# A change to a kernel

A Trainium2 kernel in raw Bass. Each change is traced through the code before it is run; then its result is given, and at the end why.

## The inputs

The reference program's inputs, by name, type and shape:

~~~text
x: float32 [8, 64, 512]
ctx_1024: float32 [8, 1601, 512]
mask_BxS2_bk0: bool [8, 1601]
L0_xattn_kv_gate: float32 []
L0_xattn_gamma_media: float32 [512]
L0_xattn_beta_media: float32 [512]
L0_xattn_gamma_lat: float32 [512]
L0_xattn_beta_lat: float32 [512]
L0_xattn_Wq: float32 [512, 512]
L0_xattn_Wk: float32 [512, 512]
L0_xattn_Wv: float32 [512, 512]
L0_xattn_Wout: float32 [512, 512]
L0_ffn_shared_w1: float32 [2048, 512]
L0_ffn_shared_w2: float32 [512, 2048]
L0_ffn_experts_w1: float32 [8, 2048, 512]
L0_ffn_experts_w2: float32 [8, 512, 2048]
L0_ffn_gate_w: float32 [8, 512]
~~~

## The kernel

This version passes the check below. Parts that the changes do not touch are left out, as marked.

~~~python
from contextlib import ExitStack
import concourse.bass as bass
from concourse import mybir
F32 = mybir.dt.float32
F16 = mybir.dt.float16
U8 = mybir.dt.uint8
U32 = mybir.dt.uint32
I32 = mybir.dt.int32
ALU = mybir.AluOpType
ACT = mybir.ActivationFunctionType
AX = mybir.AxisListType
P = 128
EPS = 1e-5
WEIGHT_SCALE = 256.0
UNSCALE = 1.0 / WEIGHT_SCALE
MASKED = -1e30
LOWEST = -3.0e38
def perceiver_kernel(nc, x, ctx_in, mask, kv_gate, gamma_media, beta_media, gamma_media_cols, gamma_lat, beta_lat,
                     wq, wk_t, wv, wout, w1, w2, gate_w_t, kv_latents, out):
    B, NQ, D = x.shape
    F = ctx_in.shape[1]
    HEADS = 8
    DH = D // HEADS
    DT = D // P
    TOK = B * NQ
    TT = TOK // P
    HQ_TILES = HEADS * NQ // P
    SCALE = float(DH) ** -0.5
    FULL = F // P
    REM = F - FULL * P
    MT = FULL + 1
    KT = MT + 1
    LAT = MT
    KEYS = F + NQ
    CHUNKS = 4
    CH = 416
    LAST = KEYS - (CHUNKS - 1) * CH
    LAST_MEDIA = LAST - NQ
    assert LAST <= 512 and FULL == 12 and DT == 4 and HQ_TILES == 4 and TT == 4
    es = ExitStack()
    first_half = ExitStack()
    with es:
        def keep(name, shape, dt):
            return es.enter_context(nc.sbuf_tensor(name, shape, dt))
        def sb(name, shape, dt):
            return first_half.enter_context(nc.sbuf_tensor(name, shape, dt))
        def sem(name):
            return es.enter_context(nc.semaphore(name))
        xres = keep("residual", [P, TT, D], F32)
        oT = [keep("heads_t_hi", [P, HQ_TILES, TOK], F16), keep("heads_t_lo", [P, HQ_TILES, TOK], F16)]
        ident = keep("ident", [P, P], F32)
        E = gate_w_t.shape[2]
        wo = [keep("wout_hi", [P, DT, D], F16), keep("wout_lo", [P, DT, D], F16)]
        gw = [keep("gate_w_hi", [P, DT, E], F16), keep("gate_w_lo", [P, DT, E], F16)]
        wo_f = sb("wout_f32", [P, DT, D], F32)
        gw_f = sb("gate_w_f32", [P, DT, E], F32)
# ... lines 57 to 65 stand in the diff
        qnow = [sb("q_now_hi", [P, HQ_TILES, P], F16), sb("q_now_lo", [P, HQ_TILES, P], F16)]
        mask_u8 = sb("mask_u8", [P, F], U8)
        mask_f = sb("mask_bias", [P, F], F32)
        gm_bc = sb("gamma_media_bc", [P, D], F32)
        bm_bc = sb("beta_media_bc", [P, D], F32)
        gm_col = sb("gamma_media_col", [P, DT], F32)
        gate_c = sb("kv_gate_col", [P, 1], F32)
        usb = sb("u_rows", [P, 2, D], F32)
        uT = [sb("u_cols_hi", [P, DT, P], F16), sb("u_cols_lo", [P, DT, P], F16)]
        stats = sb("stats", [P, MT, 6], F32)
        mv = sb("mean_var", [P, MT, 2], F32)
        rstd = sb("rstd", [P, MT], F32)
        half = sb("minus_half", [P, MT], F32)
        masked = sb("masked_bias", [P, 1], F32)
        bk = sb("beta_wk", [P, DT], F32)
        bkh = [sb("beta_wk_hi", [P, DT], F16), sb("beta_wk_lo", [P, DT], F16)]
        qb_all = sb("q_beta_all", [P, B * HQ_TILES], F32)
        qb_now = sb("q_beta_now", [P, HQ_TILES], F32)
# ... lines 84 to 86 left out
        unorm = sb("u_norm", [P, 4], F32)
        spare = sb("spare", [P, 1 + HQ_TILES * CHUNKS], F32)
        pool_spare = sb("pool_spare", [P, 1], F32)
        psim = [first_half.enter_context(nc.psum_tensor(f"p_sim{i}", [P, 512], F32)) for i in range(CHUNKS)]
        ptp = [first_half.enter_context(nc.psum_tensor(f"p_tp{i}", [P, 512], F32)) for i in range(2)]
        pum = first_half.enter_context(nc.psum_tensor("p_u_media", [P, 512], F32))
# ... lines 93 to 100 stand in the diff
        s_id, s_half, s_zero = sem("ident_ready"), sem("minus_half_ready"), sem("q_blockdiag_zeroed")
# ... lines 102 to 108 stand in the diff
        s_bk, s_qb, s_qbs = sem("beta_wk_ready"), sem("q_beta_product"), sem("q_beta_ready")
        s_wo, s_woh, s_wol = sem("wout_gate_w_loaded"), sem("wout_hi_ready"), sem("wout_lo_ready")
        s_ctx, s_mk = sem("ctx_loaded"), sem("mask_loaded")
        s_mc, s_mf = sem("mask_as_float"), sem("mask_ready")
        s_bs, s_ve, s_rd = sem("media_stats"), sem("media_var"), sem("media_rstd")
        s_norm = sem("media_normalised")
        s_nh, s_nl = sem("media_rows_hi_ready"), sem("media_rows_lo_ready")
# ... lines 116 to 134 left out
        def cells(t, last, tiles=range(KT)):
            return kept([r for k in tiles for r in AFTER[t].get(k, [])], last)
        def media_bank(t):
            return psim[3] if t == HQ_TILES - 1 else pum
        def rows(k):
            return P if k < FULL else (REM if k == FULL else NQ)
# ... lines 141 to 172 stand in the diff
            pool.dma_start(bl_bc, beta_lat.broadcast_to((P, D))).then_inc(s_aff, 16)
            pool.dma_start(gm_bc[:], gamma_media.broadcast_to((P, D))).then_inc(s_aff, 16)
# ... lines 175 to 180 stand in the diff
            pool.wait_ge(s_id, 1)
            pool.affine_select(out=ident[:], in_=ident[:], compare_op=ALU.not_equal, fill=1.0, base=0,
                               pattern=[[-1, P]], channel_multiplier=1).then_inc(s_id, 1)
            pool.wait_ge(s_half, 2)
# ... lines 185 to 190 stand in the diff
            def mask_bias(b1):
                pool.wait_ge(s_mk, b1 * 16)
                pool.tensor_tensor(pool_spare[:], masked[:], masked[:], ALU.add)
                pool.tensor_copy(mask_f[:], mask_u8[:]).then_inc(s_mc, 1)
                pool.wait_ge(s_mc, b1)
                pool.tensor_tensor(mask_f[:], mask_f[:], masked[:, 0:1].broadcast_to((P, F)), ALU.mult).then_inc(s_mf, 1)
            media_rstd(1)
            mask_bias(1)
            with pool.Fori(1, B) as b:
                media_rstd(b + 1)
                pool.wait_ge(s_sfree, CHUNKS * HQ_TILES * b)
                mask_bias(b + 1)
        @block.scalar
        def _(act):
            def split_hi(out_, in_, scale=1.0):
                return act.activation(out_, in_, ACT.Copy, scale=scale)
            act.wait_ge(s_wq, 16)
            split_hi(wqs[0], wq_f, WEIGHT_SCALE).then_inc(s_whi, 1)
            act.wait_ge(s_wk, 16)
# ... lines 210 to 215 stand in the diff
            act.wait_ge(s_zero, 1)
            for t in range(HQ_TILES):
                act.wait_ge(s_qp, t + 1)
                for i in range(2):
                    src = [*ptp, pum, pul][t][64 * i:64 * i + 64, :].rearrange("p (b n) -> p b n", n=NQ)
                    last = split_hi(qbd[0][64 * i:64 * i + 64, :, t, 64 * i:64 * i + 64], src, UNSCALE)
                last.then_inc(s_qhi, 1)
            rnd = [0]
            def take(kind, b):
                if kind[0] in "xq":
                    r = PREP.index(kind)
                    p, done = psim[r % 3], s_xhi
                    act.wait_ge(s_xp, NPREP * b + r + 1)
                else:
                    r = rnd[0]
                    rnd[0] += 1
                    p, done = ptp[r % 2], s_thi
                    act.wait_ge(s_tp, ROUNDS * b + r + 1)
                if kind[0] == "P":
                    dst = pT[kind[1] % 2][0]
                    if kind[2] < 3:
                        split_hi(dst[:, 4 * kind[2]:4 * kind[2] + 4, :], p[:].rearrange("p (k q) -> p k q", q=P)).then_inc(done, 1)
                    else:
                        split_hi(dst[0:REM, FULL, :], p[0:REM, 0:P])
                        split_hi(dst[0:NQ, LAT, :], p[0:NQ, P:2 * P]).then_inc(done, 1)
                elif kind[0] == "x":
# ... lines 242 to 245 left out
                    elif i == 12:
                        for dt in range(DT):
                            last = act.activation(xT[0][:, dt, FULL * P:F], p[:, dt * REM:(dt + 1) * REM], ACT.Copy,
                                                  scale=gm_col[:, dt:dt + 1])
                        last.then_inc(done, 1)
                    else:
                        split_hi(xT[0][:, :, F:KEYS], p[:].rearrange("p (t q) -> p t q", t=DT)[:, :, 0:NQ]).then_inc(done, 1)
                elif kind[0] == "q":
                    split_hi(qp[0][:, kind[1], :], p[:], UNSCALE).then_inc(done, 1)
                elif kind[0] == "U":
                    split_hi(uT[0][:], p[:].rearrange("p (t q) -> p t q", t=DT)).then_inc(done, 1)
# ... lines 257 to 261 left out
            def exponentials(t, b):
                act.wait_ge(s_rm, 4 * (HQ_TILES * b + t) + 4)
# ... lines 264 to 270 left out
            def row_high(b, first):
                act.wait_ge(s_norm, MT * (b + 1))
                act.wait_ge(s_ctx, 48 * (b + 1))
                if not first:
                    act.wait_ge(s_pv, HQ_TILES * b)
                for k in range(KT):
                    n = NQ if k == LAT else P
                    split_hi(xn[0][0:n, k, :], xs[0:n, k, :]).then_inc(s_nh, 1)
            def batch(b, first, last):
                row_high(b, first)
                if not first:
# ... lines 282 to 284 left out
                if not first:
# ... lines 286 to 290 left out
                if last:
                    act.wait_ge(s_wo, 32)
                    split_hi(wo[0][:], wo_f[:], WEIGHT_SCALE).then_inc(s_woh, 1)
                    split_hi(gw[0][:], gw_f[:], WEIGHT_SCALE).then_inc(s_woh, 1)
# ... lines 295 to 305 left out
            with act.Fori(1, B - 1) as b:
                batch(b, False, False)
            batch(B - 1, False, True)
            take(("U", 3), B - 1)
            take(("V", 3), B - 1)
        @block.vector
# ... lines 312 to 319 stand in the diff
                for t in range(TT):
                    last = dve.bn_stats(stats[:, t, :], src[:, t, :])
                last.then_inc(s_st, 1)
                dve.wait_ge(s_st, 3 * rep + 1)
                if rep:
                    dve.wait_ge(s_rs, 1)
# ... lines 326 to 329 left out
                dve.tensor_scalar(mv[:, 0:TT, 1], mv[:, 0:TT, 1], EPS, None, ALU.add).then_inc(s_st, 1)
                dve.wait_ge(s_rs, rep + 1)
                for t in range(TT):
                    last = dve.tensor_scalar(lat[:, t, :], src[:, t, :], mv[:, t, 0:1], rstd[:, t:t + 1], ALU.subtract, ALU.mult)
                last.then_inc(s_lr, 1)
                dve.wait_ge(s_lr, rep + 1)
            dve.wait_ge(s_aff, 96)
            for t in range(TT):
                last = dve.tensor_tensor(lat[:, t, :], lat[:, t, :], gl_bc, ALU.mult)
            last.then_inc(s_lr, 1)
# ... lines 340 to 378 stand in the diff
                    return
                last.then_inc(s_bs, 1)
                dve.wait_ge(s_bs, 2 * b1 - 1)
                dve.tensor_copy(spare[:, 0:1], stats[:, MT - 1, 0:1])
                for k in range(MT):
                    last = dve.bn_aggr(mv[:, k, :], stats[:, k, :])
                last.then_inc(s_bs, 1)
                dve.wait_ge(s_bs, 2 * b1)
                dve.tensor_scalar(mv[:, :, 1], mv[:, :, 1], EPS, None, ALU.add).then_inc(s_ve, 1)
            def queries(b):
                for h in range(2):
                    last = dve.tensor_copy(qnow[h][:], qbd[h][:, bass.ds(b, 1), :, :].rearrange("p o t q -> p (o t) q"))
                last.then_inc(s_qn, 1)
            rnd = [0]
            def take(kind, b):
                if kind[0] in "xq":
                    r = PREP.index(kind)
                    p, done = psim[r % 3], s_xfree
                    dve.wait_ge(s_xhi, NPREP * b + r + 1)
                else:
                    r = rnd[0]
                    rnd[0] += 1
                    p, done = ptp[r % 2], s_tfree
                    dve.wait_ge(s_thi, ROUNDS * b + r + 1)
                if kind[0] == "P":
                    hi, lo = pT[kind[1] % 2]
                    if kind[2] < 3:
                        s = slice(4 * kind[2], 4 * kind[2] + 4)
                        split_lo(lo[:, s, :], p[:].rearrange("p (k q) -> p k q", q=P), hi[:, s, :]).then_inc(done, 1)
                    else:
                        split_lo(lo[0:REM, FULL, :], p[0:REM, 0:P], hi[0:REM, FULL, :])
                        split_lo(lo[0:NQ, LAT, :], p[0:NQ, P:2 * P], hi[0:NQ, LAT, :]).then_inc(done, 1)
                elif kind[0] == "x":
                    i = kind[1]
                    if i < 12:
                        s = slice((i // 4) * 512, (i // 4) * 512 + 512)
                        split_lo(xT[1][:, i % 4, s], p[:], xT[0][:, i % 4, s], gm_col[:, i % 4:i % 4 + 1]).then_inc(done, 1)
                    elif i == 12:
# ... lines 417 to 420 left out
                    else:
                        split_lo(xT[1][:, :, F:KEYS], p[:].rearrange("p (t q) -> p t q", t=DT)[:, :, 0:NQ],
                                 xT[0][:, :, F:KEYS]).then_inc(done, 1)
                elif kind[0] == "q":
                    split_lo(qp[1][:, kind[1], :], p[:], qp[0][:, kind[1], :], UNSCALE).then_inc(done, 1)
                elif kind[0] == "U":
                    split_lo(uT[1][:], p[:].rearrange("p (t q) -> p t q", t=DT), uT[0][:]).then_inc(done, 1)
# ... lines 428 to 433 left out
            def chunk_max(t, c, b):
                dve.wait_ge(s_sim, CHUNKS * (HQ_TILES * b + t) + c + 1)
                dve.tensor_copy(spare[:, 1 + CHUNKS * t + c:2 + CHUNKS * t + c], psim[c][:, 0:1])
                m = LAST_MEDIA if c == CHUNKS - 1 else CH
                lo = c * CH
                ins = dve.tensor_tensor_reduce(probs[t % 2][:, lo:lo + m], psim[c][:, 0:m], mask_f[:, lo:lo + m], SCALE, LOWEST,
                                               ALU.add, ALU.max, cmax[:, t % 2, c:c + 1])
                if c == CHUNKS - 1:
                    ins = dve.tensor_scalar(probs[t % 2][:, F:KEYS], psim[c][:, m:m + NQ], SCALE, LOWEST, ALU.mult, ALU.max,
                                            accum_out=cmax[:, t % 2, 4:5])
                ins.then_inc(s_sfree, 1)
            def row_max(t, b):
                n = 4 * (HQ_TILES * b + t)
                c, m = cmax[:, t % 2, :], rmax[:, t % 2, :]
                dve.wait_ge(s_sfree, CHUNKS * (HQ_TILES * b + t) + CHUNKS)
                dve.tensor_reduce(m[:, 0:1], c[:, 0:4], AX.X, ALU.max).then_inc(s_rm, 1)
                dve.wait_ge(s_rm, n + 1)
                dve.scalar_tensor_tensor(m[:, 1:2], m[:, 0:1], qb_now[:, t:t + 1], c[:, 4:5], ALU.add, ALU.max).then_inc(s_rm, 1)
                dve.wait_ge(s_rm, n + 2)
                dve.tensor_scalar(m[:, 2:3], m[:, 1:2], -1.0, None, ALU.mult).then_inc(s_rm, 1)
                dve.tensor_tensor(m[:, 3:4], qb_now[:, t:t + 1], m[:, 1:2], ALU.subtract).then_inc(s_rm, 1)
            def attended(t, b):
                n = 6 * (HQ_TILES * b + t)
                s = rsum[:, t % 2, :]
                dve.tensor_tensor(unorm[:, 0:1], s[:, 0:1], s[:, 1:2], ALU.add).then_inc(s_u, 1)
# ... lines 459 to 461 left out
                dve.tensor_tensor(unorm[:, 2:3], unorm[:, 1:2], s[:, 0:1], ALU.mult).then_inc(s_u, 1)
                dve.wait_ge(s_pv, HQ_TILES * b + t + 1)
                dve.scalar_tensor_tensor(usb[:, 0, :], media_bank(t)[:], unorm[:, 1:2], gm_bc[:], ALU.mult, ALU.mult).then_inc(s_u, 1)
                dve.wait_ge(s_u, n + 4)
                dve.scalar_tensor_tensor(usb[:, 1, :], bm_bc[:], unorm[:, 2:3], usb[:, 0, :], ALU.mult, ALU.add).then_inc(s_u, 1)
                dve.wait_ge(s_u, n + 5)
                dve.scalar_tensor_tensor(usb[:, 0, :], pul[:], unorm[:, 1:2], usb[:, 1, :], ALU.mult, ALU.add).then_inc(s_u, 1)
            def row_low(tiles, b):
                for k in tiles:
                    n = NQ if k == LAT else P
                    dve.wait_ge(s_nh, KT * b + k + 1)
                    dve.tensor_tensor(xn[1][0:n, k, :], xs[0:n, k, :], xn[0][0:n, k, :], ALU.subtract).then_inc(s_nl, 1)
            def normalise(tiles, n):
                dve.wait_ge(s_rd, n)
# ... lines 476 to 486 stand in the diff
                dve.tensor_copy(qb_now[:], qb_all[:, bass.ds(b * HQ_TILES, HQ_TILES)]).then_inc(s_qbn, 1)
                dve.wait_ge(s_mf, b + 1)
                for c in range(CHUNKS):
                    chunk_max(0, c, b)
                    if c < 3:
# ... lines 492 to 495 left out
                if not first:
                    rnd[0] = ROUNDS - 2
                    take(("U", 3), b - 1)
                row_low(range(11, KT), b)
                chunk_max(1, 0, b)
                chunk_max(1, 1, b)
                if not first:
# ... lines 503 to 513 left out
                else:
                    dve.wait_ge(s_woh, 2)
                    for dt in range(DT):
                        split_lo(wo[1][:, dt, :], wo_f[:, dt, :], wo[0][:, dt, :], WEIGHT_SCALE)
                    split_lo(gw[1][:], gw_f[:], gw[0][:], WEIGHT_SCALE).then_inc(s_wol, 1)
                attended(0, b)
                for c in range(CHUNKS):
# ... lines 521 to 531 left out
                for c in range(CHUNKS):
                    chunk_max(3, c, b)
                    if not last and c < 2:
                        normalise(range(2 * c, 2 * c + 2), b + 2)
# ... lines 536 to 540 left out
                for r in cells(2, last):
                    take(r, b + 1 if r[0] in "xq" else b)
                    if r in NORMALISED_AFTER and not last:
                        normalise(NORMALISED_AFTER[r], b + 2)
# ... lines 545 to 547 left out
            NORMALISED_AFTER = {("P", 2, 2): range(4, 6), ("x", 0): range(6, 8), ("x", 2): range(8, 10), ("P", 2, 3): range(10, 12),
                                ("V", 1): range(12, MT)}
            batch(0, True, False)
            with dve.Fori(1, B - 1) as b:
                batch(b, False, False)
            batch(B - 1, False, True)
            attended(3, B - 1)
            take(("U", 3), B - 1)
            take(("V", 3), B - 1)
        @block.tensor
        def _(pe):
            def product(out_, lhs, rhs, first, last):
                pe.matmul(out_, lhs[0], rhs[0], start=first, stop=False)
                pe.matmul(out_, lhs[0], rhs[1], start=False, stop=False)
                return pe.matmul(out_, lhs[1], rhs[0], start=False, stop=last)
            pe.wait_ge(s_id, 2)
            pe.wait_ge(s_lat, TT)
            for dt in range(DT):
                for t in range(TT):
                    last = pe.transpose(psim[dt][:, t * P:(t + 1) * P], lat[:, t, dt * P:(dt + 1) * P], ident[:])
                last.then_inc(s_ltp, 1)
            pe.wait_ge(s_wlo, 1)
            pe.wait_ge(s_llo, DT)
            for t in range(HQ_TILES):
                for dt in range(DT):
# ... lines 573 to 585 stand in the diff
                if kind[0] in "xq":
                    r = PREP.index(kind)
                    p, done = psim[r % 3], s_xp
                    if r >= 3:
                        pe.wait_ge(s_xfree, NPREP * b + r - 2)
                    elif not (isinstance(b, int) and b == 0):
                        pe.wait_ge(s_sfree, CHUNKS * (HQ_TILES * b - 1) + r + 1)
                else:
                    r = rnd[0]
                    rnd[0] += 1
                    p, done = ptp[r % 2], s_tp
                    if not (isinstance(b, int) and b == 0 and r < 2):
                        pe.wait_ge(s_tfree, ROUNDS * b + r - 1)
                if kind[0] == "P":
                    t, g = kind[1], kind[2]
                    if g == 0:
                        pe.wait_ge(s_exp, HQ_TILES * b + t + 1)
                    tiles = range(4 * g, 4 * g + 4) if g < 3 else (FULL, LAT)
                    for i, k in enumerate(tiles):
                        n = rows(k)
                        c = k * P if k < LAT else F
                        last = pe.transpose(p[0:n, i * P:(i + 1) * P], probs[t % 2][:, c:c + n], ident[:])
                elif kind[0] == "x":
                    i = kind[1]
                    if i < 12:
                        if i % 4 == 0:
                            pe.wait_ge(s_norm, MT * b + 4 * (i // 4) + 4)
                        for j in range(4):
                            last = pe.transpose(p[:, j * P:(j + 1) * P], xs[:, (i // 4) * 4 + j, (i % 4) * P:(i % 4 + 1) * P], ident[:])
                    else:
                        k, n = (FULL, REM) if i == 12 else (LAT, P)
                        pe.wait_ge(s_norm, MT * (b + 1)) if i == 12 else pe.wait_ge(s_ctx, 48 * (b + 1))
                        for dt in range(DT):
                            last = pe.transpose(p[:, dt * n:(dt + 1) * n], xs[0:n, k, dt * P:(dt + 1) * P], ident[0:n, 0:n])
                elif kind[0] == "q":
                    dt = kind[1]
                    pe.wait_ge(s_qn, b + 1)
                    for t in range(HQ_TILES):
                        last = product(p[:, t * P:(t + 1) * P], [w[:, t, dt * P:(dt + 1) * P] for w in wk], [q[:, t, :] for q in qnow], True, True)
                elif kind[0] == "U":
                    u_round[kind[1]] = r
                    pe.wait_ge(s_u, 6 * (HQ_TILES * b + kind[1]) + 6)
                    for dt in range(DT):
# ... lines 629 to 634 stand in the diff
                last.then_inc(done, 1)
                return r
# ... lines 637 to 643 stand in the diff
                    last = product(psim[c][:, 0:n], [q[:, dt, t * P:(t + 1) * P] for q in qp],
                                   [v[:, dt, c * CH:c * CH + n] for v in xT], dt == 0, dt == DT - 1)
                last.then_inc(s_sim, 1)
            def attend(t, k, b):
                if k == 0:
                    if t == HQ_TILES - 1:
                        pe.wait_ge(s_sfree, CHUNKS * (HQ_TILES * b + t) + CHUNKS)
                    elif not (isinstance(b, int) and b == 0 and t == 0):
                        pe.wait_ge(s_u, 6 * (HQ_TILES * b + t) - 2)
                    if t == 0:
                        pe.wait_ge(s_nl, KT * (b + 1))
                if k == LAT and not (isinstance(b, int) and b == 0 and t == 0):
                    pe.wait_ge(s_u, 6 * (HQ_TILES * b + t))
                if k % 4 == 0:
                    pe.wait_ge(s_tfree, ROUNDS * b + p_rounds[t][k // 4] + 1)
                n = rows(k)
                o = pul if k == LAT else media_bank(t)
                last = product(o[:], [q[0:n, k, :] for q in pT[t % 2]], [v[0:n, k, :] for v in xn],
# ... lines 662 to 671 stand in the diff
                        attend(t, k, b)
                        for r in cells(t, last, [k]):
                            n = give(r, b + 1 if r[0] in "xq" else b)
                            if r[0] == "P":
                                p_rounds[r[1]].append(n)
                pe.wait_ge(s_xfree, NPREP * (b + 1))
                for c in range(CHUNKS):
                    scores(0, c, b)
                if not first:
                    rnd[0] = ROUNDS - 2
                    give(("U", 3), b - 1)
                for c in range(CHUNKS):
                    scores(1, c, b)
                    if c == 1:
                        if not first:
# ... lines 687 to 693 left out
                for t in (1, 2):
                    for c in range(CHUNKS):
# ... lines 696 to 702 left out
            with pe.Fori(1, B - 1) as b:
                batch(b, False, False)
            batch(B - 1, False, True)
            give(("U", 3), B - 1)
            give(("V", 3), B - 1)
        first_half.close()
        second_half(nc, es, xres, oT, ident, wo, gw, s_wol, w1, w2, out)
def second_half(nc, es, xres, oT, ident, wo, gw, s_wol, w1, w2, out):
    TT, D = xres.shape[1], xres.shape[2]
    DT = D // P
    TOK = TT * P
    NQ = P // 2
    NSETS, NJ, _, _, HC = w1.shape
# ... lines 716 to 718 left out
    def sb(name, shape, dt):
        return es.enter_context(nc.sbuf_tensor(name, shape, dt))
    def sem(name):
        return es.enter_context(nc.semaphore(name))
# ... lines 723 to 759 left out
    before = sb("before", [P, P], F16)
# ... lines 761 to 792 left out
    s_half, s_zero, s_iota = sem("minus_half2_ready"), sem("self_probs_zeroed"), sem("iota_ready")
# ... lines 794 to 805 left out
    s_wlo = [sem(f"w{k + 1}_lo_ready") for k in range(2)]
# ... lines 807 to 837 left out
    def _(sp):
        def load(s, j, first):
            sets = slice(s, s + 1) if isinstance(s, int) else bass.ds(s, 1)
            for k, w in enumerate((w1, w2)):
                if not first:
                    sp.wait_ge(s_wh[k], NJ * s + j - 1)
                    sp.wait_ge(s_wlo[k], NJ * s + j - 1)
                sp.dma_start(wst[k][j % 2][:], w[sets, j].rearrange("o p t h -> p (o t) h")).then_inc(s_wl[k][j % 2], 16)
# ... lines 846 to 850 left out
        for i in range(TT):
            sp.wait_ge(s_ye, i + 1)
            sp.dma_start(out.rearrange("b n d -> (b n) d")[i * P:(i + 1) * P, :], x2[:, i, :]).then_inc(s_out, 16)
        sp.wait_ge(s_out, 16 * TT)
    @block.gpsimd
    def _(pool):
# ... lines 857 to 866 left out
        def block_(e, k, n, parity, prefetch):
# ... lines 868 to 871 left out
            pool.tensor_tensor(slot_now[:], slot[:, :, experts].rearrange("p t o -> p (t o)"),
                               block_start[:, ks].broadcast_to((P, TT)), ALU.subtract).then_inc(s_sn, 1)
# ... lines 874 to 882 left out
    def _(act):
# ... lines 884 to 895 left out
        act.wait_ge(s_zero, 1)
# ... lines 897 to 907 left out
        def hidden(j):
            for ht in range(HT):
# ... lines 910 to 913 left out
                act.activation(hf[:, ht % 2, :], pb[4 + ht % 2][:], ACT.Silu, scale=UNSCALE).then_inc(s_hf, 1)
# ... lines 915 to 936 left out
        def block_(e, k, n, parity, prefetch):
# ... lines 938 to 941 left out
            def silu(j):
# ... lines 943 to 945 left out
                act.activation(bf[:, j % 2, :], pb[4 + j % 2][:], ACT.Silu, scale=UNSCALE).then_inc(s_bf, 1)
# ... lines 947 to 966 left out
    def _(dve):
        def low(s, j, k, parity, chunk):
            hi, lo = split_weights(parity, chunk, k)
            dve.wait_ge(s_wh[k], NJ * s + j + 1)
            for t in range(4):
                last = dve.scalar_tensor_tensor(lo[:, t, :], wst[k][j % 2][:, t, :], WEIGHT_SCALE, hi[:, t, :], ALU.mult, ALU.subtract)
            last.then_inc(s_wlo[k], 1)
        dve.memset(pbd, 0.0).then_inc(s_zero, 1)
# ... lines 975 to 982 left out
        def layernorm(src, dst, ready, n, done, make):
            for i in range(TT):
                make(i)
                dve.wait_ge(ready, i + 1)
                last = dve.bn_stats(stats[:, i, :], src[:, i, :])
# ... lines 988 to 993 left out
            dve.tensor_scalar(mv[:, :, 1], mv[:, :, 1], EPS, None, ALU.add).then_inc(s_st, 1)
            dve.wait_ge(s_rs, n + 1)
            for i in range(TT):
                dve.tensor_scalar(dst[:, i, :], src[:, i, :], mv[:, i, 0:1], rstd[:, i:i + 1],
                                  ALU.subtract, ALU.mult).then_inc(done, 1)
        def add_projected(i):
            dve.wait_ge(s_y, i + 1)
            dve.scalar_tensor_tensor(x1[:, i, :], pb[i][:], UNSCALE, xres[:, i, :], ALU.mult, ALU.add).then_inc(s_x1, 1)
        def add_attended(i):
            dve.wait_ge(s_so, i + 1)
            dve.tensor_tensor(x2[:, i, :], pb[4 + i][:], x1[:, i, :], ALU.add).then_inc(s_x2, 1)
        layernorm(x1, x2n, s_x1, 0, s_n2, add_projected)
        low(0, 0, 0, 0, 0)
        for i in range(TT):
            dve.wait_ge(s_ss, i + 1)
            for b in range(2):
                r = slice(NQ * b, NQ * b + NQ)
                last = dve.tensor_reduce(smax[r, i:i + 1], pb[i][r, r], AX.X, ALU.max, negate=True)
            last.then_inc(s_mx, 1)
# ... lines 1013 to 1019 stand in the diff
        for i in range(TT):
            c = slice(i * P, (i + 1) * P)
            dve.wait_ge(s_h3, i + 1)
            dve.tensor_tensor(x3T[1][:, :, c], pb[i][:].rearrange("p (t q) -> p t q", q=P), x3T[0][:, :, c], ALU.subtract).then_inc(s_l3, 1)
        def hidden(j):
            for ht in range(HT):
                n = HT * j + ht
                dve.wait_ge(s_hf, n + 1)
                if j >= 2:
                    dve.wait_ge(s_yp, TT * (j - 1))
# ... lines 1030 to 1040 stand in the diff
            dve.max(top[:, i, :], logits[:, i, :]).then_inc(s_g2, 1)
        for i in range(TT):
            dve.wait_ge(s_g2, i + 1)
            dve.max_index(topi[:, i, :], top[:, i, :], logits[:, i, :]).then_inc(s_g3, 1)
            dve.tensor_tensor(gate[:, i, 0:1], top[:, i, 1:2], top[:, i, 0:1], ALU.subtract).then_inc(s_gt, 1)
        dve.wait_ge(s_g3, TT)
# ... lines 1047 to 1054 left out
        dve.tensor_tensor(chosen[:], hot[0][:], hot[1][:], ALU.add).then_inc(s_rt, 1)
# ... lines 1056 to 1058 left out
        for i in range(TT):
            dve.wait_ge(s_r3h, i + 1)
            dve.tensor_tensor(x3r[1][:, i, :], x3n[:, i, :], x3r[0][:, i, :], ALU.subtract).then_inc(s_r3l, 1)
        dve.wait_ge(s_ge, 1)
        dve.tensor_scalar(gate[:, :, 2], gate[:, :, 1], 1.0, None, ALU.add).then_inc(s_g4, 1)
# ... lines 1064 to 1066 left out
        dve.tensor_tensor(gate[:, :, 2], gate[:, :, 3], gate[:, :, 1], ALU.mult).then_inc(s_g4, 1)
        dve.wait_ge(s_g4, 4)
        for i in range(TT):
            last = dve.tensor_scalar(first_gate[:, i, :], hot[0][:, i, :], gate[:, i, 3:4], None, ALU.mult)
        last.then_inc(s_g5, 1)
        dve.wait_ge(s_g5, 1)
        for i in range(TT):
            last = dve.scalar_tensor_tensor(gates[:, i, :], hot[1][:, i, :], gate[:, i, 2:3], first_gate[:, i, :], ALU.mult, ALU.add)
# ... lines 1075 to 1078 left out
        dve.tensor_tensor(gsplit[:, :, :, 1], gates[:], gsplit[:, :, :, 0], ALU.subtract).then_inc(s_g5, 1)
        low(0, 2, 0, 0, 0)
        dve.wait_ge(s_rk, 1)
        dve.scalar_tensor_tensor(rank1[:], p_t[:, 0:TT * E].rearrange("p (t e) -> p t e", e=E), 1.0, chosen[:], ALU.add, ALU.mult).then_inc(s_rt, 1)
        dve.wait_ge(s_rt, 4)
        dve.tensor_scalar(slot[:], rank1[:], -1.0, None, ALU.add).then_inc(s_rt, 1)
        counts = p_t[0:1, TT * E:(TT + 1) * E]
        dve.tensor_copy(table[0:1, 0:E], counts)
        dve.tensor_scalar(run[:, 3, PAD:], counts, P + 0.5, 1.0, ALU.is_gt, ALU.add).then_inc(s_rt, 1)
        for i, k in enumerate((2, 3)):
            dve.wait_ge(s_rt, 6 + i)
            dst = run[:, 2 if k == 2 else 0, PAD:]
            dve.scalar_tensor_tensor(dst, counts, k * P + 0.5, run[:, 3 if k == 2 else 2, PAD:], ALU.is_gt, ALU.add).then_inc(s_rt, 1)
        for i in range(3):
            a, b = i % 2, (i + 1) % 2
            dve.wait_ge(s_rt, 8 + i)
            dve.tensor_tensor(run[:, b, PAD:], run[:, a, PAD:], run[:, a, PAD - (1 << i):PAD + E - (1 << i)], ALU.add).then_inc(s_rt, 1)
# ... lines 1096 to 1107 left out
        def y_low(n):
            dve.wait_ge(s_yh, n + 1)
            dve.scalar_tensor_tensor(yb[1][:], p_y[:], gslot[:, 0:1], yb[0][:], ALU.mult, ALU.subtract).then_inc(s_yl, 1)
        def block_(e, k, n, parity, prefetch):
# ... lines 1112 to 1115 left out
            def hidden_low(j):
                dve.wait_ge(s_bhh, n * NJ + (j + 1))
                dve.tensor_tensor(bT[1][:, j, :], bf[:, j % 2, :], bT[0][:, j, :], ALU.subtract).then_inc(s_bl, 1)
# ... lines 1119 to 1136 left out
        for i in range(TT):
            dve.wait_ge(s_yp, NJ * TT + i + 1)
            dve.scalar_tensor_tensor(x2[:, i, :], pb[i][:], UNSCALE, x2[:, i, :], ALU.mult, ALU.add).then_inc(s_ye, 1)
    @block.tensor
    def _(pe):
        def product(out_, lhs, rhs, first, last):
            pe.matmul(out_, lhs[0], rhs[0], start=first, stop=False)
            pe.matmul(out_, lhs[0], rhs[1], start=False, stop=False)
            return pe.matmul(out_, lhs[1], rhs[0], start=False, stop=last)
# ... lines 1146 to 1174 left out
        def hidden(j):
            pe.wait_ge(s_wlo[0], j + 1)
# ... lines 1177 to 1184 left out
        def output(j):
            pe.wait_ge(s_wlo[1], j + 1)
# ... lines 1187 to 1222 left out
        def block_(e, k, n, parity, prefetch):
            def b_hidden(j):
                if isinstance(k, int):
                    pe.wait_ge(s_wlo[0], (e + 1) * NJ + (j + 1))
# ... lines 1227 to 1234 left out
            def b_output(j):
                if isinstance(k, int):
                    pe.wait_ge(s_wlo[1], (e + 1) * NJ + (j + 1))
# ... lines 1238 to 1266 left out
def kernel(x, ctx_1024, mask_BxS2_bk0, L0_xattn_kv_gate, L0_xattn_gamma_media, L0_xattn_beta_media, L0_xattn_gamma_lat,
# ... lines 1268 to 1274 left out
    def given(name, a):
        arrays[name] = np.ascontiguousarray(a)
        return nc.dram_tensor(name, arrays[name].shape, mybir.dt.from_np(arrays[name].dtype), kind="ExternalInput").ap()
    D = x.shape[2]
    DT = D // P
    HC = 512
    w1 = np.concatenate([np.asarray(L0_ffn_shared_w1)[None], np.asarray(L0_ffn_experts_w1)])
    w2 = np.concatenate([np.asarray(L0_ffn_shared_w2)[None], np.asarray(L0_ffn_experts_w2)])
    sets, hidden, _ = w1.shape
# ... lines 1284 to 1288 left out
    perceiver_kernel(
        nc,
        x=given("x", np.asarray(x)),
        ctx_in=given("ctx", np.asarray(ctx_1024)),
        mask=given("mask", np.asarray(mask_BxS2_bk0)),
# ... lines 1294 to 1306 left out
        kv_latents=nc.dram_tensor("kv_latents", (x.shape[0] * x.shape[1], D), F32, kind="Internal").ap(),
# ... lines 1308 to 1311 left out
~~~

## The check

Each version is built for the chip and then run in the instruction-level simulator with its race detector on. The run must end, and the outputs must be finite and agree with the reference within bounds. A version can fail by a data race, a semaphore race, a deadlock, NaN or inf, wrong values, a read of memory that it has not written, or a refusal by the build. The simulator fills memory that was never written with NaN and refuses most reads of bytes that still belong to an earlier tile.

## Change 1, to the kernel above

~~~diff
--- before.py
+++ after.py
@@ -57,9 +57,13 @@
         xs = sb("media_f32", [P, KT, D], F32)
         xn = [sb("media_rows_hi", [P, KT, D], F16), sb("media_rows_lo", [P, KT, D], F16)]
         xT = [sb("media_cols_hi", [P, DT, KEYS + 1], F16), sb("media_cols_lo", [P, DT, KEYS + 1], F16)]
-        probs = [sb(f"probs{i}", [P, KEYS], F32) for i in range(2)]
-        pT = [[sb(f"probs_t{i}_{h}", [P, KT, P], F16) for h in ("hi", "lo")] for i in range(2)]
-        qp = [sb("q_keyspace_hi", [P, DT, 512], F16), sb("q_keyspace_lo", [P, DT, 512], F16)]
+        probs_all = sb("probs", [P, 2 * KEYS], F32)
+        probs = [probs_all[:, i * KEYS:(i + 1) * KEYS] for i in range(2)]
+        pT_all = sb("probs_t", [P, 4 * KT * P], F16)
+        pT = [[pT_all[:, (2 * i + h) * KT * P:(2 * i + h + 1) * KT * P].rearrange("p (k q) -> p k q", q=P) for h in range(2)]
+              for i in range(2)]
+        qp_all = sb("q_keyspace", [P, 2 * DT * 512], F16)
+        qp = [qp_all[:, h * DT * 512:(h + 1) * DT * 512].rearrange("p (t q) -> p t q", q=512) for h in range(2)]
         wk = [sb("wk_t_hi", [P, DT, D], F16), sb("wk_t_lo", [P, DT, D], F16)]
         wvs = [sb("wv_hi", [P, DT, D], F16), sb("wv_lo", [P, DT, D], F16)]
         qbd = [sb("q_blockdiag_hi", [P, B, HQ_TILES, P], F16), sb("q_blockdiag_lo", [P, B, HQ_TILES, P], F16)]
@@ -93,8 +97,11 @@
         pul = first_half.enter_context(nc.psum_tensor("p_u_latent", [P, 512], F32))
         lat = xT[0][:, :, :].rearrange("p a b -> p (a b)").bitcast(F32)[:, 0:TT * D].rearrange("p (t d) -> p t d", t=TT)
         kvl = xT[1][:, :, :].rearrange("p a b -> p (a b)").bitcast(F32)[:, 0:TT * D].rearrange("p (t d) -> p t d", t=TT)
-        wq_f, wk_f, wv_f = xs[:, 0:4, :], xs[:, 4:8, :], xs[:, 8:12, :]
-        gl_bc, bl_bc = xs[:, 12, :], xs[:, 13, :]
+        wq_f = pT_all[:].bitcast(F32)[:, 0:DT * D].rearrange("p (t d) -> p t d", t=DT)
+        wk_f = probs_all[:, 0:DT * D].rearrange("p (t d) -> p t d", t=DT)
+        wv_f = qp_all[:].bitcast(F32).rearrange("p (t d) -> p t d", t=DT)
+        gl_bc = pT_all[:].bitcast(F32)[:, DT * D:(DT + 1) * D]
+        bl_bc = probs_all[:, DT * D:(DT + 1) * D]
         latT = [xn[h][:, 0:4, :] for h in range(2)]
         wqs = [xn[h][:, 4:8, :] for h in range(2)]
         s_xin, s_aff, s_wq, s_wk, s_wv = sem("x_loaded"), sem("affine_loaded"), sem("wq_loaded"), sem("wk_loaded"), sem("wv_loaded")
@@ -102,7 +109,8 @@
         s_st = sem("setup_stats")
         s_rs, s_lr, s_bt, s_qbn = sem("setup_rstd"), sem("latents_step"), sem("beta_step"), sem("q_beta_now_ready")
         s_lat = sem("latents_ready")
-        s_kvst = sem("kv_latents_stored")
+        s_kvl, s_kvst = sem("kv_latents_ready"), sem("kv_latents_stored")
+        s_xz = sem("media_padding_zeroed")
         s_whi, s_wlo = sem("weights_hi"), sem("weights_lo")
         s_ltp, s_lhi, s_llo = sem("latents_transposed"), sem("latents_t_hi"), sem("latents_t_lo")
         s_qp, s_qhi, s_qlo = sem("q_product"), sem("q_hi"), sem("q_lo")
@@ -141,32 +149,37 @@
         block = first_half.enter_context(nc.Block())
         @block.sync
         def _(sp):
+            def one(b):
+                return bass.ds(b, 1) if not isinstance(b, int) else slice(b, b + 1)
+            def load_media(b):
+                sp.dma_start(xs[:, 0:FULL, :], ctx_in[one(b), 0:FULL * P, :].rearrange("o (t p) d -> p (o t) d", p=P)).then_inc(s_ctx, 16)
+                sp.dma_start(xs[0:REM, FULL, :], ctx_in[one(b), FULL * P:F, :].rearrange("o p d -> (o p) d")).then_inc(s_ctx, 16)
+            def load_latents(b):
+                rows_of_b = kv_latents.rearrange("(b n) d -> b n d", n=NQ)[one(b), :, :]
+                sp.dma_start(xs[0:NQ, LAT, :], rows_of_b.rearrange("o p d -> (o p) d")).then_inc(s_ctx, 16)
+            def load_mask(b):
+                sp.dma_start(mask_u8[:, :], mask[one(b), :].broadcast_to((P, F))).then_inc(s_mk, 16)
             sp.dma_start(xres[:], x.rearrange("b n d -> (b n) d").rearrange("(t p) d -> p t d", p=P)).then_inc(s_xin, 16)
             sp.dma_start(wq_f, wq.rearrange("(t p) n -> p t n", p=P)).then_inc(s_wq, 16)
+            sp.wait_ge(s_xz, 1)
+            load_media(0)
             sp.dma_start(wk_f, wk_t.rearrange("(t p) n -> p t n", p=P)).then_inc(s_wk, 16)
             sp.dma_start(wv_f, wv.rearrange("(t p) n -> p t n", p=P)).then_inc(s_wv, 16)
-            sp.wait_ge(s_lat, 2 * TT)
+            load_mask(0)
+            sp.wait_ge(s_kvl, TT)
             sp.dma_start(kv_latents.rearrange("(t p) d -> p t d", p=P), kvl).then_inc(s_kvst, 16)
             sp.wait_ge(s_kvst, 16)
-            def load_batch(b, first):
-                if first:
-                    sp.wait_ge(s_whi, 3)
-                    sp.wait_ge(s_wlo, 3)
-                    sp.wait_ge(s_bk, 1)
-                else:
-                    sp.wait_ge(s_nh, KT * b)
-                    sp.wait_ge(s_nl, KT * b)
-                    sp.wait_ge(s_mf, b)
-                bs = bass.ds(b, 1) if not isinstance(b, int) else slice(b, b + 1)
-                sp.dma_start(xs[:, 0:FULL, :], ctx_in[bs, 0:FULL * P, :].rearrange("o (t p) d -> p (o t) d", p=P)).then_inc(s_ctx, 16)
-                sp.dma_start(xs[0:REM, FULL, :], ctx_in[bs, FULL * P:F, :].rearrange("o p d -> (o p) d")).then_inc(s_ctx, 16)
-                sp.dma_start(xs[0:NQ, LAT, :], kv_latents.rearrange("(b n) d -> b n d", n=NQ)[bs, :, :].rearrange("o p d -> (o p) d")).then_inc(s_ctx, 16)
-                sp.dma_start(mask_u8[:, :], mask[bs, :].broadcast_to((P, F))).then_inc(s_mk, 16)
-            load_batch(0, True)
+            sp.wait_ge(s_ctx, 32)
+            load_latents(0)
             sp.dma_start(wo_f[:], wout.rearrange("(t p) n -> p t n", p=P)).then_inc(s_wo, 16)
             sp.dma_start(gw_f[:], gate_w_t).then_inc(s_wo, 16)
             with sp.Fori(1, B) as b:
-                load_batch(b, False)
+                sp.wait_ge(s_nh, KT * b)
+                sp.wait_ge(s_nl, KT * b)
+                sp.wait_ge(s_mf, b)
+                load_media(b)
+                load_latents(b)
+                load_mask(b)
         @block.gpsimd
         def _(pool):
             pool.dma_start(gl_bc, gamma_lat.broadcast_to((P, D))).then_inc(s_aff, 16)
@@ -175,6 +188,7 @@
             pool.dma_start(bm_bc[:], beta_media.broadcast_to((P, D))).then_inc(s_aff, 16)
             pool.dma_start(gm_col[:], gamma_media_cols).then_inc(s_aff, 16)
             pool.dma_start(gate_c[:], kv_gate.broadcast_to((P, 1))).then_inc(s_aff, 16)
+            pool.memset(xs[:, FULL:KT, :], 0.0).then_inc(s_xz, 1)
             pool.memset(ident[:], 0.0).then_inc(s_id, 1)
             pool.memset(masked[:], MASKED).then_inc(s_half, 1)
             pool.memset(half[:], -0.5).then_inc(s_half, 1)
@@ -185,6 +199,9 @@
             for n in range(2):
                 pool.wait_ge(s_st, 3 * (n + 1))
                 pool.tensor_tensor(rstd[:, 0:TT], mv[:, 0:TT, 1], half[:, 0:TT], ALU.pow).then_inc(s_rs, 1)
+                if n == 0:
+                    pool.memset(qbd[0][:], 0.0)
+                    pool.memset(qbd[1][:], 0.0).then_inc(s_zero, 1)
             def media_rstd(n):
                 pool.wait_ge(s_ve, n)
                 pool.tensor_tensor(rstd[:], mv[:, :, 1], half[:], ALU.pow).then_inc(s_rd, 1)
@@ -210,6 +227,10 @@
             split_hi(wk[0][:], wk_f, WEIGHT_SCALE).then_inc(s_whi, 1)
             act.wait_ge(s_wv, 16)
             split_hi(wvs[0][:], wv_f, WEIGHT_SCALE).then_inc(s_whi, 1)
+            act.wait_ge(s_aff, 96)
+            for t in range(TT):
+                act.wait_ge(s_lat, t + 1)
+                split_hi(kvl[:, t, :], lat[:, t, :], gate_c[:, 0:1]).then_inc(s_kvl, 1)
             for dt in range(DT):
                 act.wait_ge(s_ltp, dt + 1)
                 split_hi(latT[0][:, dt, :], psim[dt][:]).then_inc(s_lhi, 1)
@@ -312,8 +333,6 @@
         def _(dve):
             def split_lo(out_, in_, hi, scale=1.0):
                 return dve.scalar_tensor_tensor(out_, in_, scale, hi, ALU.mult, ALU.subtract)
-            dve.memset(qbd[0][:], 0.0)
-            dve.memset(qbd[1][:], 0.0).then_inc(s_zero, 1)
             dve.wait_ge(s_xin, 16)
             n = 0
             for rep, src in ((0, xres), (1, lat)):
@@ -340,39 +359,14 @@
             dve.wait_ge(s_lr, 3)
             for t in range(TT):
                 dve.tensor_tensor(lat[:, t, :], lat[:, t, :], bl_bc, ALU.add).then_inc(s_lat, 1)
-            dve.wait_ge(s_lat, TT)
-            for t in range(TT):
-                dve.tensor_scalar(kvl[:, t, :], lat[:, t, :], gate_c[:, 0:1], None, ALU.mult).then_inc(s_lat, 1)
-            for n, (w, f) in enumerate(((wqs, wq_f), (wk, wk_f), (wvs, wv_f))):
-                dve.wait_ge(s_whi, n + 1)
+            def weight_low(n, w, f):
+                dve.wait_ge(s_whi, n)
                 for dt in range(DT):
                     last = split_lo(w[1][:, dt, :], f[:, dt, :], w[0][:, dt, :], WEIGHT_SCALE)
                 last.then_inc(s_wlo, 1)
-            for t in range(DT):
-                last = dve.tensor_tensor_reduce(usb[:, 0, :] if t % 2 == 0 else usb[:, 1, :], wk_f[:, t, :], bm_bc[:], 1.0, 0.0, ALU.mult, ALU.add, bk[:, t:t + 1])
-                last.then_inc(s_bt, 1)
-                dve.wait_ge(s_bt, t + 1)
-            dve.tensor_copy(bkh[0][:], bk[:]).then_inc(s_bt, 1)
-            dve.wait_ge(s_bt, DT + 1)
-            dve.memset(xs[:, FULL:KT, :], 0.0).then_inc(s_bt, 1)
-            dve.tensor_tensor(bkh[1][:], bk[:], bkh[0][:], ALU.subtract).then_inc(s_bk, 1)
-            for dt in range(DT):
-                dve.wait_ge(s_lhi, dt + 1)
-                split_lo(latT[1][:, dt, :], psim[dt][:], latT[0][:, dt, :]).then_inc(s_llo, 1)
-            for t in range(HQ_TILES):
-                dve.wait_ge(s_qhi, t + 1)
-                for i in range(2):
-                    s = slice(64 * i, 64 * i + 64)
-                    src = [*ptp, pum, pul][t][s, :].rearrange("p (b n) -> p b n", n=NQ)
-                    last = split_lo(qbd[1][s, :, t, s], src, qbd[0][s, :, t, s], UNSCALE)
-                last.then_inc(s_qlo, 1)
-            dve.wait_ge(s_qlo, HQ_TILES)
-            dve.wait_ge(s_qb, 1)
-            dve.tensor_scalar(qb_all[:], psim[0][:, 0:B * HQ_TILES], SCALE, None, ALU.mult).then_inc(s_qbs, 1)
-            dve.wait_ge(s_qbs, 1)
             def media_stats(b1, tiles):
                 if 0 in tiles:
-                    dve.wait_ge(s_ctx, 48 * b1)
+                    dve.wait_ge(s_ctx, 32 if isinstance(b1, int) and b1 == 1 else 48 * b1)
                 for k in tiles:
                     last = dve.bn_stats(stats[:, k, :], xs[:, k, :])
                 if MT - 1 not in tiles:
@@ -476,11 +470,37 @@
                 for k in tiles:
                     dve.tensor_scalar(xs[:, k, :], xs[:, k, :], mv[:, k, 0:1], rstd[:, k:k + 1],
                                       ALU.subtract, ALU.mult).then_inc(s_norm, 1)
+            weight_low(1, wqs, wq_f)
+            for dt in range(DT):
+                dve.wait_ge(s_lhi, dt + 1)
+                split_lo(latT[1][:, dt, :], psim[dt][:], latT[0][:, dt, :]).then_inc(s_llo, 1)
             media_stats(1, range(MT))
+            weight_low(2, wk, wk_f)
+            normalise(range(0, 4), 1)
+            for t in range(HQ_TILES):
+                dve.wait_ge(s_qhi, t + 1)
+                for i in range(2):
+                    s = slice(64 * i, 64 * i + 64)
+                    src = [*ptp, pum, pul][t][s, :].rearrange("p (b n) -> p b n", n=NQ)
+                    last = split_lo(qbd[1][s, :, t, s], src, qbd[0][s, :, t, s], UNSCALE)
+                last.then_inc(s_qlo, 1)
+                normalise(range(4 + 3 * t, min(7 + 3 * t, MT)), 1) if t < 3 else None
+            dve.wait_ge(s_qlo, HQ_TILES)
             queries(0)
-            normalise(range(MT), 1)
+            dve.wait_ge(s_kvst, 16)
             for r in PREP:
                 take(r, 0)
+            for t in range(DT):
+                last = dve.tensor_tensor_reduce(usb[:, t % 2, :], wk_f[:, t, :], bm_bc[:], 1.0, 0.0, ALU.mult, ALU.add, bk[:, t:t + 1])
+                last.then_inc(s_bt, 1)
+                dve.wait_ge(s_bt, t + 1)
+            dve.tensor_copy(bkh[0][:], bk[:]).then_inc(s_bt, 1)
+            dve.wait_ge(s_bt, DT + 1)
+            dve.tensor_tensor(bkh[1][:], bk[:], bkh[0][:], ALU.subtract).then_inc(s_bk, 1)
+            weight_low(3, wvs, wv_f)
+            dve.wait_ge(s_qb, 1)
+            dve.tensor_scalar(qb_all[:], psim[3][:, 0:B * HQ_TILES], SCALE, None, ALU.mult).then_inc(s_qbs, 1)
+            dve.wait_ge(s_qbs, 1)
             def batch(b, first, last):
                 if not first:
                     attended(3, b - 1)
@@ -573,13 +593,6 @@
                     last = product([*ptp, pum, pul][t][:], [w[:, dt, t * P:(t + 1) * P] for w in wqs],
                                    [l[:, dt, :] for l in latT], dt == 0, dt == DT - 1)
                 last.then_inc(s_qp, 1)
-            pe.wait_ge(s_bk, 1)
-            pe.wait_ge(s_qlo, HQ_TILES)
-            for b in range(B):
-                for t in range(HQ_TILES):
-                    n = b * HQ_TILES + t
-                    last = product(psim[0][:, n:n + 1], [q[:, b, t, :] for q in qbd], [v[:, t:t + 1] for v in bkh], True, True)
-            last.then_inc(s_qb, 1)
             rnd = [0]
             u_round = {}
             def give(kind, b):
@@ -629,6 +642,8 @@
                         last = pe.transpose(p[:, dt * P:(dt + 1) * P], usb[:, 0, dt * P:(dt + 1) * P], ident[:])
                 else:
                     t = kind[1]
+                    if isinstance(b, int) and b == 0 and t == 0:
+                        pe.wait_ge(s_wlo, 3)
                     pe.wait_ge(s_tfree, ROUNDS * b + u_round[t] + 1)
                     for dt in range(DT):
                         last = product(p[:, 0:P], [w[:, dt, t * P:(t + 1) * P] for w in wvs], [u[:, dt, :] for u in uT], dt == 0, dt == DT - 1)
@@ -637,7 +652,9 @@
             def scores(t, c, b):
                 if t > 0:
                     pe.wait_ge(s_sfree, CHUNKS * (HQ_TILES * b + t - 1) + c + 1)
-                elif c == CHUNKS - 1 and not (isinstance(b, int) and b == 0):
+                elif c == CHUNKS - 1 and isinstance(b, int) and b == 0:
+                    pe.wait_ge(s_qbs, 1)
+                elif c == CHUNKS - 1:
                     pe.wait_ge(s_u, 6 * HQ_TILES * b - 2)
                 n = LAST if c == CHUNKS - 1 else CH
                 for dt in range(DT):
@@ -662,10 +679,16 @@
                                k in (0, LAT), k in (FULL, LAT))
                 if k == LAT:
                     last.then_inc(s_pv, 1)
-            pe.wait_ge(s_wlo, 3)
-            pe.wait_ge(s_qbs, 1)
+            pe.wait_ge(s_wlo, 2)
             for r in PREP:
                 give(r, 0)
+            pe.wait_ge(s_bk, 1)
+            pe.wait_ge(s_qlo, HQ_TILES)
+            for b in range(B):
+                for t in range(HQ_TILES):
+                    n = b * HQ_TILES + t
+                    last = product(psim[3][:, n:n + 1], [q[:, b, t, :] for q in qbd], [v[:, t:t + 1] for v in bkh], True, True)
+            last.then_inc(s_qb, 1)
             def batch(b, first, last):
                 def attend_all(t):
                     for k in range(KT):
@@ -1013,7 +1036,6 @@
         for i in range(TT):
             dve.wait_ge(s_ex, i + 1)
             dve.reciprocal(srec[:, i:i + 1], ssum[:, i:i + 1]).then_inc(s_rc, 1)
-        for i in range(TT):
             dve.wait_ge(s_rc, i + 1)
             dve.tensor_scalar(pbd[:, i, :], pbd[:, i, :], srec[:, i:i + 1], None, ALU.mult).then_inc(s_pn, 1)
         layernorm(x2, x3n, s_x2, 1, s_n3, add_attended)
@@ -1030,11 +1052,11 @@
                 dve.tensor_copy(hT[j % 2][0][:, ht, :], hf[:, ht % 2, :]).then_inc(s_hh, 1)
                 dve.wait_ge(s_hh, n + 1)
                 dve.tensor_tensor(hT[j % 2][1][:, ht, :], hf[:, ht % 2, :], hT[j % 2][0][:, ht, :], ALU.subtract).then_inc(s_hl, 1)
-        low(0, 0, 1, 0, 0)
+        low(0, 1, 0, 0, 1)
         dve.wait_ge(s_lg, 1)
         dve.tensor_scalar(logits[:], p_y[:, 0:TT * E].rearrange("p (t e) -> p t e", e=E), UNSCALE, None, ALU.mult).then_inc(s_g1, 1)
         hidden(0)
-        low(0, 1, 0, 0, 1)
+        low(0, 0, 1, 0, 0)
         low(0, 1, 1, 0, 1)
         for i in range(TT):
             dve.wait_ge(s_g1, 1)
~~~

### Trace

1. Hunks in order.
   - `probs`, `pT`, `qp` become views of `probs_all`, `pT_all`, `qp_all`.
   - `wq_f`, `wk_f`, `wv_f`, `gl_bc`, `bl_bc` move from `xs` into those three tensors.
   - Semaphores `s_kvl` and `s_xz` are new.
   - The sync queue is split: media and mask load early, latents after `s_kvst`.
   - Pool gains the `xs` padding memset and the `qbd` memsets.
   - ScalarE gains the `kvl` product. VectorE loses `qbd`, `kvl`, padding and setup blocks, which return reordered after `normalise` as `weight_low` and others.
   - PE moves the q-beta product after `PREP`, from `psim[0]` to `psim[3]`, with waits `s_wlo` 2, `s_wlo` 3 and `s_qbs`.
   - Second half: the reciprocal loop is fused and `low` calls are reordered.

2. Do the aliases fit? The `lat` and `kvl` reshape `"p (t d) -> p t d", t=TT` and `FULL*P` loads agree with D = DT*P = 512, KT = 14, MT = 13, LAT = 13. `pT_all` holds 4*14*128 = 7168 F16, which is 3584 F32. `wq_f` takes 0..2047 and `gl_bc` 2048..2559. `probs_all` has 2*KEYS F32 with KEYS at least 1600, so `wk_f` and `bl_bc` end at 2560 inside it. `qp_all` holds 4096 F16, which is 2048 F32, exactly `wv_f`. All fit.

3. Is `xs` safe as media lands early? Pool's `pool.memset(xs[:, FULL:KT, :], 0.0).then_inc(s_xz, 1)` precedes `sp.wait_ge(s_xz, 1)`. `load_media(0)` brings `s_ctx` to 32, and sync waits for 32 before `load_latents(0)`, which makes 48. `media_stats(1, ...)` waits for 32 and reads tiles 0..12 only. The first `x` 13 transpose and `row_high` wait for 48. No count is shared ambiguously, because the latents DMA is issued only after 32 has arrived.

4. Is `kvl` safe? ScalarE writes it from `lat` after `s_lat` t+1 and `s_aff` 96, with a per-partition scale in `gate_c`, the same operand kind as `gm_col` in the x rounds. Sync waits for `s_kvl` 4, stores, and `s_kvst` reaches 16. `kvl` lies in `xT[1]`, which VectorE first rewrites in `take` after `dve.wait_ge(s_kvst, 16)`. `lat` lies in `xT[0]`, which ScalarE rewrites in its own `take`, after waiting for every `s_ltp`, so PE has finished reading `lat`. Closed.

5. `wq_f` in `pT_all`: ScalarE reads it for `wqs[0]`, VectorE in `weight_low(1, wqs, wq_f)`. The first `pT` write needs `s_tp`, which PE posts only after `pe.wait_ge(s_wlo, 2)`. `gl_bc` is read before `s_lat`, earlier still. Closed.

6. `wk_f` in `probs_all`: ScalarE's read ends at `s_whi` 2. VectorE reads it in `weight_low(2, ...)` and again in `tensor_tensor_reduce(..., wk_f[:, t, :], ...)`. The first `probs` write is `chunk_max(0, 0, 0)` inside `batch(0, ...)`, later on that engine's program, after waits on `s_bt`, `s_qbs` and `s_sim`. So `wk_f` is intact at both reads. Closed.

7. Normalise and queue progress. The ranges are 0..3, then t = 0: 4..6, t = 1: 7..9, t = 2: 10..12; 13 tiles, so `s_norm` reaches MT. `weight_low(1)` makes `s_wlo` 1, which releases PE's q product together with `s_llo` 4; that in turn yields `s_qp`, `s_qhi`, `s_qlo`. `weight_low(2)` makes 2 and releases PE's `PREP`. `s_zero` now comes from Pool after `s_rs` 1, which needs only VectorE's first statistics. No printed cycle appears here.

8. PE's moved q-beta product writes `psim[3]`, whose earlier contents, the transposed latents, were read before `s_llo` 4. `PREP` uses `psim[r % 3]` only. It waits for `s_bk`, posted after VectorE's `PREP` takes, which PE has already fed. `scores(0, 3, 0)` waits for `s_qbs` 1 before overwriting the bank. Closed.

9. `wv_f` in `qp_all`: who reads it last, and does something overwrite it first? ScalarE reads it at `split_hi(wvs[0][:], wv_f, WEIGHT_SCALE)`, early. VectorE's read is `weight_low(3, wvs, wv_f)`, placed after
   `for r in PREP: take(r, 0)`.
   The q rounds are members of `PREP`, since both takes use `PREP.index(kind)` for kinds in `"xq"`, and `scores` in batch 0 needs `qp` after `pe.wait_ge(s_xfree, NPREP * (b + 1))`. In a q round ScalarE runs `split_hi(qp[0][:, kind[1], :], p[:], UNSCALE)`, and VectorE runs `split_lo(qp[1][:, kind[1], :], ...)`.

10. Byte ranges. `qp[0]` is F16 0..2047 of `qp_all`, F32 words 0..1023, which is `wv_f[:, 0:2, :]`. `qp[1]` is words 1024..2047, `wv_f[:, 2:4, :]`. After the q rounds of all four `dt`, no word of `wv_f` is left. `PREP` itself is defined in lines left out, but its q entries must cover the four `dt` that `scores` reads.

11. Is this a race instead? The DMA into `wv_f` is waited for by ScalarE at `s_wv` 16 before its later `qp[0]` writes. VectorE waits for `s_xhi` of each round before its `qp[1]` write and before the late read. ScalarE's old read of `wv_f` comes earlier in its own FIFO and is covered by the `s_xhi` increments; the Trainium skill states that ScalarE and VectorE are strict FIFO. VectorE's own `qp[1]` writes are separated from the late read by its `s_bt` waits. Thus every access is ordered, the order simply puts the overwrite first. The bytes were also written, so no unwritten read arises.

12. What does `weight_low(3)` compute? It takes F32 words made of two F16 query numbers, times 256, minus `wvs[0]`. An F16 of about 0.3 in the high half has exponent 13, giving an F32 exponent field of 104..111, about 2^-20. The product is negligible, so `wvs[1]` is roughly `-wvs[0]`. The smaller `qp[1]` residues give still smaller words. Reaching F16 infinity would need the high F16 to be about 3.75 or more, which is improbable for a projected query with weights small enough for a scale of 256.

13. Effect: the V `product` sums hi*hi + hi*lo + lo*hi over `wvs` and `uT`. With lo near -hi for the weight, `wvs` hi plus lo cancels and the value projection is almost zero. The attended heads are lost from `oT`, so the output carries nearly none of the cross attention, far outside rounding.

14. Second half: the fused loop keeps `dve.wait_ge(s_rc, i + 1)` between the reciprocal and its use, so it is sound. `low(0, 1, 0, 0, 1)` now precedes `hidden(0)` and waits for `s_wh[0]` 2; `low(0, 0, 1, 0, 0)` follows it. ScalarE's order of those high halves is left out, so no finding is drawn.

15. Ranking: the overwritten `wv_f` of steps 9 to 13 is certain on every schedule, orderly, and finite for ordinary weights. A non-finite F16 from a large query is a small remainder, and the unseen order in step 14 another. The forecast is wrong values from the value projection's low half.

Verdict before the run: it gives wrong values (chance of passing: 4 in 100).

### Result

The version produced NaN or inf.

~~~text
NonfiniteError: wv_lo has 647 nonfinite elements, 3.948974609375%
~~~

## Trying a fix

Steps 9 to 12 found it: `weight_low(3, wvs, wv_f)` reads query bytes. 3.95% is 647 of 16384, one 128×128 `wvs[1]` operand; values of about 3.75, called improbable, occur. The read must precede the q rounds: before `queries(0)`, whose `s_qn` gates every q round.

~~~diff
--- before.py
+++ after.py
@@ -487,4 +487,5 @@
                 normalise(range(4 + 3 * t, min(7 + 3 * t, MT)), 1) if t < 3 else None
             dve.wait_ge(s_qlo, HQ_TILES)
+            weight_low(3, wvs, wv_f)
             queries(0)
             dve.wait_ge(s_kvst, 16)
@@ -498,5 +499,4 @@
             dve.wait_ge(s_bt, DT + 1)
             dve.tensor_tensor(bkh[1][:], bk[:], bkh[0][:], ALU.subtract).then_inc(s_bk, 1)
-            weight_low(3, wvs, wv_f)
             dve.wait_ge(s_qb, 1)
             dve.tensor_scalar(qb_all[:], psim[3][:, 0:B * HQ_TILES], SCALE, None, ALU.mult).then_inc(s_qbs, 1)
~~~

VectorE reads `wv_f` before it posts `s_qn`, and PE, then ScalarE, reach `qp[0]` only after that count. `qp[1]` follows on VectorE itself. `s_whi` 3 comes from ScalarE's early splits, so no cycle arises, and `s_wlo` still counts 1, 2, 3. The remaining risk is a hidden second fault, chiefly ScalarE's left-out order in the second half, where `low(0, 1, 0, 0, 1)` now precedes `hidden(0)`. Chance of passing: 88 in 100.

The patched version passed the check.

The run confirms the order fault and cures it: every q round now waits, through `s_qn`, until VectorE has read `wv_f`. It was not run on a chip. The aliases and the early loads stay. The patch gives up taking the V weights' low half after the `PREP` takes, so `queries(0)` now stands behind it. That the failing operand was one block of `wvs[1]` is inferred from the percentage. The second-half hunks were not tested alone, and ScalarE's order there is left out, so only the pass speaks for the reordered `low` calls. `PREP` is also defined in lines left out: that the q rounds belong to it is read from `PREP.index(kind)`.

## Why change 1 failed

The deciding rule comes from the code: a staged buffer's last read must come before the first write of the tensor that shares its bytes. Waits that put the overwrite first leave no race to report, and here, where `wv_f` and `qp` are views of the one tensor `qp_all`, only the values show it.

The non-finite values come from the view. A float32 exponent field formed from the upper F16 is eight times its exponent plus its top three fraction bits. A magnitude of 3.75 gives 16*8+7 = 135, so the word is at least 2^8, and times `WEIGHT_SCALE` it overflows F16.

The same order would spoil the value weights on a chip (not run).

In the passing kernel `wv_f` lay in `xs`, was split before `PREP`, and `load_batch` waited for `s_wlo` 3 before reloading.

The trace in hindsight. Steps 9 to 11 reached the overwrite. Step 12 worked out the right threshold, then called it "improbable for a projected query with weights small enough for a scale of 256".

That reason bounds nothing useful: times 256, F16 stays finite for weights up to nearly 256. The printed code also shows that these queries are not yet reduced: `qp[0]` is written with `UNSCALE`, which only undoes `WEIGHT_SCALE`, while the attention `SCALE` enters later, in `chunk_max`. Input magnitudes are not printed, so non-finite words deserved more than the "small remainder" that step 15 left them.

Step 12's "The product is negligible" is also too broad: a query of magnitude 2 gives field 128, a word of at least 2, and at least 512 after the scale, which is finite but not negligible. Step 13 inherits both errors: cancellation against `wvs[0]` holds only where the word is small, and step 15 ranks the outcomes accordingly.

To carry over. When a staging buffer is re-aliased onto a tensor written later, compare its last read with the first overwrite. If F16 pairs are then read as float32, bound the upper half's magnitude before forecasting finite values.
